# A change to a kernel

A Trainium2 kernel in raw Bass. Each change is traced through the code before it is run; then its result is given, and at the end why.

## The inputs

From the reference program:

~~~python
kernel_name = 'mk_decoder_postln_d2_seqx_r4_80c7e3'
~~~

The reference program's inputs, by name, type and shape:

~~~text
x: float32 [8, 256, 256]
ctx_1024: float32 [8, 120, 256]
L0_attn_kernel: float32 [3, 16, 256, 64]
L0_attn_WO: float32 [1, 1024, 256]
L0_xattn_Wq: float32 [256, 256]
L0_xattn_bq: float32 [256]
L0_xattn_Wk: float32 [256, 256]
L0_xattn_bk: float32 [256]
L0_xattn_Wv: float32 [256, 256]
L0_xattn_bv: float32 [256]
L0_xattn_Wo: float32 [256, 256]
L0_xattn_bo: float32 [256]
L0_ffn_w_gate: float32 [1024, 256]
L0_ffn_w_up: float32 [1024, 256]
L0_ffn_w_down: float32 [256, 1024]
L1_attn_ln1_g: float32 [256]
L1_attn_ln1_b: float32 [256]
L1_attn_ln2_g: float32 [256]
L1_attn_ln2_b: float32 [256]
L1_attn_Wq: float32 [256, 256]
L1_attn_bq: float32 [256]
L1_attn_Wk: float32 [256, 256]
L1_attn_bk: float32 [256]
L1_attn_Wv: float32 [256, 256]
L1_attn_bv: float32 [256]
L1_attn_Wi: float32 [256, 1]
L1_attn_bi: float32 [1]
L1_attn_Wf: float32 [256, 1]
L1_attn_bf: float32 [1]
L1_attn_Wo: float32 [256, 256]
L1_attn_bo: float32 [256]
L1_attn_W1: float32 [256, 768]
L1_attn_b1: float32 [768]
L1_attn_W2: float32 [768, 256]
L1_attn_b2: float32 [256]
L1_xattn_Wq: float32 [256, 256]
L1_xattn_bq: float32 [256]
L1_xattn_Wk1: float32 [256, 256]
L1_xattn_bk1: float32 [256]
L1_xattn_Wk2: float32 [256, 256]
L1_xattn_bk2: float32 [256]
L1_xattn_Wv1: float32 [256, 256]
L1_xattn_bv1: float32 [256]
L1_xattn_Wv2: float32 [256, 256]
L1_xattn_bv2: float32 [256]
L1_xattn_Wo: float32 [256, 256]
L1_xattn_bo: float32 [256]
L1_xattn_g0: float32 [256]
L1_xattn_beta0: float32 [256]
L1_xattn_g1: float32 [256]
L1_xattn_beta1: float32 [256]
L1_ffn_cn_w1: float32 [256, 256]
L1_ffn_cn_b1: float32 [256]
L1_ffn_cn_w2: float32 [256, 128]
L1_ffn_cn_b2: float32 [128]
L1_ffn_cn_w3: float32 [128, 64]
L1_ffn_cn_b3: float32 [64]
L1_ffn_cn_w4: float32 [64, 1]
L1_ffn_cn_b4: float32 [1]
L1_ffn_gc_w1: float32 [256, 128]
L1_ffn_gc_b1: float32 [128]
L1_ffn_gc_w2: float32 [128, 64]
L1_ffn_gc_b2: float32 [64]
L1_ffn_gc_w3: float32 [64, 1]
L1_ffn_gc_b3: float32 [1]
L1_ffn_adaptive_range: float32 [1]
~~~

## The kernel

This version passes the check below. Parts that the changes do not touch are left out, as marked.

~~~python
from contextlib import ExitStack
import concourse.bass as bass
from concourse import mybir
ALU = mybir.AluOpType
ACT = mybir.ActivationFunctionType
AX = mybir.AxisListType
F32 = mybir.dt.float32
BF16 = mybir.dt.bfloat16
P = 128
EPS = 1e-5
MAGIC = 12582912.0
COL_NAMES = ["L0_xattn_bq", "L0_xattn_bk", "L1_attn_ln1_g", "L1_attn_ln1_b", "L1_attn_ln2_g",
             "L1_attn_ln2_b", "L1_attn_b1", "L1_xattn_bq", "L1_xattn_bk1", "L1_xattn_bk2",
             "L1_xattn_g0", "L1_xattn_beta0", "L1_ffn_cn_b1", "L1_ffn_cn_b2", "L1_ffn_gc_b1"]
ROW_NAMES = ["L0_xattn_bv", "L0_xattn_bo", "L1_attn_bv", "L1_attn_bo", "L1_attn_b2",
# ... lines 16 to 19 left out
    def __init__(self, sem, per, before=0, stride=1):
        self.sem, self.per, self.before, self.stride = sem, per, before, stride
    def at(self, it, k):
        return it * self.per + self.before + self.stride * (k - 1) + 1
def first_pass(it):
    return isinstance(it, int) and it == 0
def decoder(nc, I, out):
    x, ctx_in = I["x"], I["ctx_1024"]
    B, S, D = x.shape
    M = ctx_in.shape[1]
    H, DH0 = I["L0_attn_kernel"].shape[1], I["L0_attn_kernel"].shape[3]
    DH = D // H
    KD = D // P
    NB = 2
    NI = B // NB
    T = NB * S // P
    TS = S // P
    N = NB * S
    J = H * DH0 // P
    HC = P // DH
# ... lines 40 to 48 left out
    with ExitStack() as es:
        def sb(name, shape, dt=F32):
            return es.enter_context(nc.sbuf_tensor(name, shape, dt))
        def signal(name, per=1):
            return Signal(es.enter_context(nc.semaphore(name)), per)
        def signals(name, steps, each=1):
            sem = es.enter_context(nc.semaphore(name))
            return {n: Signal(sem, each * len(steps), each * i) for i, n in enumerate(steps)}
        def signal_rounds(name, steps, rounds=1):
            sem = es.enter_context(nc.semaphore(name))
            return [Signal(sem, rounds * len(steps), i, len(steps)) for i in range(len(steps))]
        PS = es.enter_context(nc.psum_tensor("PS", [P, 8, 512], F32))
        def bank(n):
            return PS[:, n, :]
# ... lines 63 to 65 left out
        TOKEN_X = (3, 6)
        ATTEND = (4, 5, 3, 6)
        SCORE_1 = (3, 4, 5, 6)
        MLP_OUT = (2, 1)
# ... lines 70 to 76 stand in the diff
        ident16 = sb("ident16", [P, P], BF16)
        upto = sb("upto", [P, S])
        ones = upto[:, P:2 * P]
        causal = sb("causal", [P, TS, S])
        head_mask = sb("head_mask", [P, HC])
        head_mask16 = sb("head_mask16", [P, HC])
        quarter_mask, quarter_mask16 = sb("quarter_mask", [P, HC // 2]), sb("quarter_mask16", [P, HC // 2])
# ... lines 84 to 88 left out
        def view(room, first, parts, shape, dt=F32):
            n = 1
            for d in shape:
                n *= d
            words = n if dt == F32 else n // 2
            flat = room[0:parts, first:first + words]
            flat = flat if dt == F32 else flat.bitcast(dt)
            names = ["abcde"[i] for i in range(len(shape))]
            return flat.rearrange("p (%s) -> p %s" % (" ".join(names), " ".join(names)),
                                  **dict(zip(names[1:], shape[1:])))
# ... lines 99 to 108 left out
        m_w = {n: view(late, 512 * i, P, [KD, D]) for i, n in enumerate(("Wv", "Wo"))}
        w1 = view(late, 1024, P, [KD, F1])
        w2 = view(late, 2560, P, [C1, D])
        c_w = {n: view(late, 4096 + 512 * i, P, [KD, D]) for i, n in enumerate(("Wq", "Wk1", "Wk2", "Wv1", "Wv2", "Wo"))}
# ... lines 113 to 115 left out
        wfi = sb("wfi", [P, KD, 2])
# ... lines 117 to 121 left out
        col, first = {}, 0
        for n in COL_NAMES:
            width = I[n].shape[0] // P
# ... lines 125 to 129 left out
        row = {n: rows[:, i, :] for i, n in enumerate(ROW_NAMES)}
        scalars = sb("scalars", [P, len(SCALAR_NAMES)])
        bfi, b4, gb3, reach = scalars[:, 0:2], scalars[:, 2:3], scalars[:, 3:4], scalars[:, 4:5]
# ... lines 133 to 139 left out
        xa = sb("xa", [P, T, D])
        ctx = sb("ctx", [M, NB, D])
        x3_room, xh_room, x5_room = sb("x3_room", [P, T * D]), sb("xh_room", [P, T * D]), sb("x5_room", [P, T * D])
        x1_room, x2_room = sb("x1_room", [P, T * D]), sb("x2_room", [P, T * D])
        xs = {"1": view(x1_room, 0, P, [T, D]), "2": view(x2_room, 0, P, [T, D])}
# ... lines 145 to 148 left out
        res = sb("res", [P, T, D])
        turned_a = sb("turned_a", [P, KD, N])
        x_t = view(x3_room, 0, P, [T, D])
        turned_x = sb("turned_x", [P, KD, N])
        V, Q, K, E, R = 0, 4096, 8192, 12288, 16384
        work = sb("work", [P, R + 2240])
# ... lines 155 to 177 left out
        mv = sb("mv", [P, T, 2])
        var = sb("var", [P, T])
        rstd = sb("rstd", [P, T])
        var_h, rstd_h = sb("var_h", [P, NB, 2, TS]), sb("rstd_h", [P, NB, 2, TS])
# ... lines 182 to 198 left out
        vm = view(work, E, P, [T, D + 1])
        om = view(work, E + 2052, P, [T, D])
        z_fi = sb("z_fi", [P, T, 2])
# ... lines 202 to 216 left out
        k1m = [view(x1_room, 544 * i, P, [2, 2, M]) for i in range(2)]
        HP = HC // 2
        nmax1 = sb("nmax1", [M, 2, HP, 2])
        sum1 = sb("sum1", [M, 2, HP, 2])
        inv1 = sb("inv1", [M, 2, HP, 2])
        e1 = view(work, E, M, [2, HP, 2, S])
# ... lines 223 to 228 stand in the diff
        x5_twisted = view(x2_room, 0, P, [T, D])
        h1 = view(work, E + 1024, P, [KD, N])
        h2 = view(work, E + 2048, P, [N])
        h3 = view(work, E + 2048 + N, G3, [N])
        tf = view(xh_room, 0, P, [NB, S])
        cpl = (view(xh_room, N, P, [NB, S]), view(work, R + 256, P, [NB, S]))
        mixed = view(work, R + 768, P, [NB, S])
# ... lines 236 to 249 left out
        got = {n: signal("got_" + n) for n in ("v0", "qk0", "o0", "x0", "ffn0", "ctx", "attn1", "x1", "ffn1",
# ... lines 251 to 260 left out
        w_scaled = signal("w_scaled")
        w_rounding = signal("w_rounding")
        w_rounded = signal("w_rounded")
# ... lines 264 to 270 stand in the diff
            sem = es.enter_context(nc.semaphore(name))
            return {n: Signal(sem, each, *places[n]) for n in steps}
        TAIL = {"z0": (10, 2), "z1": (11, 3), "5": (13, 2)}
        EARLY = {"1": (0, 1), "2": (2, 1), "3": (4, 1), "m": (6, 1), "4": (8, 1)}
        NORMS = {**EARLY, **TAIL, "out": (16, 1)}
# ... lines 276 to 282 stand in the diff
        q0_done, q0_kept = signal("q0_done", J), signal("q0_kept", J)
        k0_done, k0_kept = signal("k0_done", J), signal("k0_kept", J)
        U0 = J * NB
        s0_done, m0_done, p0_done = signal("s0_done", U0 * 2), signal("m0_done", U0 * 2), signal("p0_done", U0 * 2)
        i0_done, n0_done = signal("i0_done", U0), signal("n0_done", U0)
        t0_done = signal("t0_done", 2 * U0)
        t0_kept_v, t0_kept_a = signal("t0_kept_dve", U0), signal("t0_kept_act", U0)
        av0_done, o0_kept = signal("av0_done", U0), signal("o0_kept", J)
# ... lines 291 to 306 left out
        silu_done, hid_done = signal("silu_done", T), signal("hid_done", T)
        h_max, h_clip, h_inv, h_down, h_scale, h_tmp = signal_rounds(
            "h_steps", ("max", "clip", "inverse", "later scale", "scale", "rounding"), T)
        h_q = signal("h_q", T)
        hq_turned, hq_kept = signal("hq_turned", T), signal("hq_kept", T)
        y3_done = signal("y3_done", TS)
        vm_done, vm_kept = signal("vm_done", TS), signal("vm_kept", TS)
# ... lines 314 to 321 stand in the diff
        den_done, dinv_done, gated_done = signal("den_done", T), signal("dinv_done", T), signal("gated_done", T)
        xm_done = signal("xm_done", T)
        z1_done, z1_kept, lm_done, mt_done = (signal(n, C1) for n in ("z1_done", "z1_kept", "lm_done", "mt_done"))
        xr_part, xr_done = signal("xr_part"), signal("xr_done")
        y4_done = signal("y4_done", TS)
        GX = NB * KD
        q1_done, q1_kept = signal("q1_done", NB), signal("q1_kept", NB)
        s1_done, m1_done, p1_done = (signal(n, GX * HC) for n in ("s1_done", "m1_done", "p1_done"))
        i1_done, v1p_done, av1_done = (signal(n, 2 * GX) for n in ("i1_done", "v1p_done", "av1_done"))
        o1_kept = signal("o1_kept", GX)
        o1_turned = signal("o1_turned", TS)
# ... lines 333 to 338 stand in the diff
        hh1_kept, hh2_done, hh2_kept, hh3_done, hh3_kept = (
# ... lines 340 to 347 stand in the diff
        gg1_kept, gg2_kept, gg3_tanh = signal_rounds("gg_act_steps", ("gelu 1", "gelu 2", "tanh"), NB)
        base_done = signal("base_done", NB)
        N_CONST = 13
# ... lines 351 to 356 left out
        def load_x(sp, it):
            if not first_pass(it):
                sp.wait_ge(normed["1"].sem, normed["1"].at(it - 1, NB))
            sp.dma_start(xa[:, :, :], x[it * NB:(it + 1) * NB].rearrange("b (t p) d -> p (b t) d", p=P)).then_inc(x_in.sem, 16)
        def load_x_to_turn(sp, it):
            if not first_pass(it):
                sp.wait_ge(turned["xa"].sem, turned["xa"].at(it - 1, NB))
            if not (isinstance(it, int) and it < 2):
                sp.wait_ge(o1_kept.sem, o1_kept.at(it - 2, GX))
# ... lines 366 to 370 left out
        def store(sp, it):
            sp.wait_ge(normed["out"].sem, normed["out"].at(it, NB))
            sp.dma_start(out[it * NB:(it + 1) * NB].rearrange("b (t p) d -> p (b t) d", p=P), y[:, :, :]).then_inc(out_sent.sem, 16)
        @blk.sync
        def _(sp):
            load_x_to_turn(sp, 0)
            for n, w in ((2, wv0), (0, wq0), (1, wk0)):
                for k in range(KD):
                    sp.dma_start(w[:, k, :].rearrange("p (h d) -> p h d", h=H),
                                 I["L0_attn_kernel"][n, :, k * P:(k + 1) * P, :].rearrange("h p d -> p h d")
                                 ).then_inc(got["v0" if n == 2 else "qk0"].sem, 16)
# ... lines 382 to 384 left out
            for e in range(2):
                sp.dma_start(wo0[e * DH0:(e + 1) * DH0, :, :], wo[e]).then_inc(got["o0"].sem, 16)
            for n in xw_names:
                sp.dma_start(x0n[n][:, :, :], by_tile(I["L0_xattn_" + n], KD)).then_inc(got["x0"].sem, 16)
            for n, k in (("gate", C0), ("up", C0), ("down", KD)):
                sp.dma_start(wn[n][:, :, :], by_tile(I["L0_ffn_w_" + n], k)).then_inc(got["ffn0"].sem, 16)
# ... lines 391 to 393 left out
            for n in ("Wk1", "Wk2", "Wv1", "Wv2"):
                sp.dma_start(c_w[n][:, :, :], by_tile(I["L1_xattn_" + n], KD)).then_inc(got["ctx"].sem, 16)
            for n in ("Wv", "Wo"):
                sp.dma_start(m_w[n][:, :, :], by_tile(I["L1_attn_" + n], KD)).then_inc(got["attn1"].sem, 16)
            sp.dma_start(w1[:, :, :], by_tile(I["L1_attn_W1"], KD)).then_inc(got["attn1"].sem, 16)
            sp.dma_start(w2[:, :, :], by_tile(I["L1_attn_W2"], C1)).then_inc(got["attn1"].sem, 16)
            for e, n in enumerate(("Wf", "Wi")):
                for k in range(KD):
                    sp.dma_start(wfi[:, k, e:e + 1], I["L1_attn_" + n][k * P:(k + 1) * P, :]).then_inc(got["attn1"].sem, 16)
            for n in ("Wq", "Wo"):
                sp.dma_start(c_w[n][:, :, :], by_tile(I["L1_xattn_" + n], KD)).then_inc(got["x1"].sem, 16)
            for t, n, k in ((n_w1, "cn_w1", KD), (n_w2, "cn_w2", KD), (g_w1, "gc_w1", KD)):
                sp.dma_start(t[:, :, :], by_tile(I["L1_ffn_" + n], k)).then_inc(got["ffn1"].sem, 16)
            for t, n in ((n_w3, "cn_w3"), (n_w4, "cn_w4"), (g_w2, "gc_w2"), (g_w3, "gc_w3")):
                sp.dma_start(t[:, :], I["L1_ffn_" + n]).then_inc(got["ffn1"].sem, 16)
# ... lines 409 to 418 left out
        def _(pe):
            def turn(it, name, src, b):
                for c in range(KD):
                    for ts in range(TS):
                        mm = pe.transpose(bank(TURN_BANK[name][b])[:, c * S + ts * P:c * S + (ts + 1) * P],
                                          src[:, TS * b + ts, c * P:(c + 1) * P], ident[:, :])
                mm.then_inc(turned[name].sem, 1)
# ... lines 426 to 431 stand in the diff
                        mm = pe.matmul(bank(n)[:, c * S:(c + 1) * S], weight[:, k, c * P:(c + 1) * P],
                                       src[:, k, b * S:(b + 1) * S], start=(k == 0), stop=(k == KD - 1))
                return mm
            def project_batch(it, lhs, weight, kc, b, n):
                for t in range(TS * b, TS * b + TS):
                    mm = project_rows(it, lhs, weight, kc, D, t, n)
                return mm
# ... lines 439 to 443 left out
            def turn_cross_weights():
                pe.wait_ge(got["x0"].sem, 16 * len(xw_names))
# ... lines 446 to 453 left out
            def total_weights():
                pe.wait_ge(w_summed.sem, 3)
                pe.wait_ge(ctx_kept.sem, 1)
                pe.matmul(bank(7)[:, 0:3], ones[:, :], w_sum[:, :], start=True, stop=True).then_inc(w_totalled.sem, 1)
# ... lines 458 to 476 left out
                    pe.wait_ge(kept["xa"].sem, kept["xa"].at(it, NB))
# ... lines 478 to 492 left out
            def keys0(it, j):
                if j == 0:
                    pe.wait_ge(q0_kept.sem, q0_kept.at(it, J))
                elif j == 4:
                    pe.wait_ge(p1_done.sem, p1_done.at(it - 1, GX * HC))
                elif j == 6:
                    pe.wait_ge(gg3_tanh.sem, gg3_tanh.at(it - 1, NB))
                elif j == 7:
                    pe.wait_ge(summed["out"].sem, summed["out"].at(it - 1, 1))
                else:
                    pe.wait_ge(k0_kept.sem, k0_kept.at(it, min(j, 4)))
                for k in range(KD):
                    mm = pe.matmul(bank(KEY_FILL[j]), wk0[:, k, j * P:(j + 1) * P], turned_x[:, k, :],
                                   start=(k == 0), stop=(k == KD - 1))
                mm.then_inc(k0_done.sem, 1)
# ... lines 508 to 511 left out
                        pe.wait_ge(kept["xa"].sem, NB)
# ... lines 513 to 641 left out
                pe.wait_ge(kept["x1"].sem, kept["x1"].at(it, b + 1))
# ... lines 643 to 683 left out
                project_batch(it, oxt, x0w["Wo"], KD, b, TOKEN_X[b]).then_inc(yx_done.sem, 1)
# ... lines 685 to 700 left out
            def up(it, t):
                if t > 0:
                    pe.wait_ge(hid_done.sem, hid_done.at(it, t))
# ... lines 704 to 724 left out
            def gates(it, b):
                pe.wait_ge(kept["h"].sem, kept["h"].at(it, b + 1))
                for t in range(TS * b, TS * b + TS):
                    for k in range(KD):
# ... lines 729 to 734 stand in the diff
            def outputs_m(it, b):
                project_batch(it, turned_a, m_w["Wo"], KD, b, TOKEN_X[b]).then_inc(om_done.sem, 1)
            def decays(it):
                pe.wait_ge(lf_ready.sem, lf_ready.at(it, 1))
                for b in range(NB):
                    pe.wait_ge(fi_log.sem, fi_log.at(it, 1))
# ... lines 741 to 749 left out
            def attend_m(it):
                pe.wait_ge(vm_kept.sem, vm_kept.at(it, NB))
                for b in range(NB):
                    if b == 1:
                        pe.wait_ge(om_biased.sem, om_biased.at(it, NB))
# ... lines 755 to 760 left out
            def mlp1(it, u):
                b, c0 = u // (C1 // 2), 2 * (u % (C1 // 2))
                if c0 == 0:
                    pe.wait_ge(kept["m"].sem, kept["m"].at(it, b + 1))
# ... lines 765 to 773 left out
            def mlp2(it, b):
                pe.wait_ge(mt_done.sem, mt_done.at(it, C1 // 2 * (b + 1)))
                pe.wait_ge(v1_kept.sem, v1_kept.at(it, b + 1))
                project_batch(it, mt, w2, C1, b, MLP_OUT[b]).then_inc(y4_done.sem, 1)
            def queries_1(it, b):
                pe.wait_ge(kept["x4"].sem, kept["x4"].at(it, b + 1))
                project_columns(c_w["Wq"], b, QUERY_1[b], turned_a).then_inc(q1_done.sem, 1)
# ... lines 781 to 795 left out
            def weigh_1(it, m):
# ... lines 797 to 799 left out
                if g > 1:
                    pe.wait_ge(o1_kept.sem, o1_kept.at(it, g - 1))
# ... lines 802 to 806 left out
            def turn_back(it, b):
                pe.wait_ge(o1_kept.sem, o1_kept.at(it, KD * (b + 1)))
                for ts in range(TS):
                    for c in range(KD):
                        mm = pe.transpose(bank(BACK[b])[:, ts * D + c * P:ts * D + (c + 1) * P],
# ... lines 812 to 819 stand in the diff
            def net_1_twisted(it, b):
                for c in range(KD):
                    for k in range(KD):
                        weight = n_w1[:, 0, c * P:(c + 1) * P] if k == 0 else n_w1m[:, c * P:(c + 1) * P]
                        mm = pe.matmul(bank(TWISTED[b])[:, c * S:(c + 1) * S], weight,
                                       turned_a[:, 1 - k, b * S:(b + 1) * S], start=(k == 0), stop=(k == KD - 1))
# ... lines 826 to 840 left out
            def global_net_1(it, b, then):
                pe.wait_ge(kept["c0"].sem, kept["c0"].at(it, b + 1))
# ... lines 843 to 853 left out
            def coupled_ffn(it, then=None):
                for step in STEPS:
                    for b, r in step:
                        if r == 0:
                            pe.wait_ge(normed["5"].sem, normed["5"].at(it, b + 1))
# ... lines 859 to 892 left out
                    pe.wait_ge(kept["xa"].sem, kept["xa"].at(it, b))
# ... lines 894 to 924 left out
                        pe.wait_ge(kept["xa"].sem, kept["xa"].at(1, NB))
# ... lines 926 to 954 left out
            def ffn0(it, then=None):
# ... lines 956 to 980 left out
                if then is not None:
                    queries0(then, 2)
                down(it, 3)
# ... lines 984 to 995 stand in the diff
                outputs_m(it, 1)
                decays(it)
                if then is not None:
# ... lines 999 to 1010 left out
            def cross1(it, then=None):
# ... lines 1012 to 1015 left out
                for n in range(0, GX * HC, 2):
# ... lines 1017 to 1023 left out
                    if then is not None and n in (6, 10, 14):
                        keys0(then, (n - 6) // 4)
                    if n % HP == 2 and n > HP:
                        weigh_1(it, n // HP - 1)
# ... lines 1028 to 1053 stand in the diff
                cross1(it, then)
                coupled_ffn(it, then)
            pe.wait_ge(const_ready.sem, N_CONST)
            pe.wait_ge(zeroed.sem, N_ZEROED)
# ... lines 1058 to 1067 left out
        def _(act):
            def keep(it, name, b, scale=None, bias=None):
                n = TURN_BANK[name][b]
                act.wait_ge(turned[name].sem, turned[name].at(it, b + 1))
                if scale is None:
                    op = act.copy(turned_a[:, :, b * S:(b + 1) * S], bank(n).rearrange("p (c s) -> p c s", c=KD))
                else:
                    for c in range(KD):
                        op = act.activation(turned_a[:, c, b * S:(b + 1) * S], bank(n)[:, c * S:(c + 1) * S], ACT.Identity,
                                            scale=scale[:, c:c + 1], bias=bias[:, c:c + 1])
                op.then_inc(kept[name].sem, 1)
            def keep_queries(it, b, n, dst, bias, done, signal_kept):
                act.wait_ge(done.sem, done.at(it, b + 1))
                for c in range(KD):
                    op = act.activation(dst[:, c, b * S:(b + 1) * S], bank(n)[:, c * S:(c + 1) * S], ACT.Identity,
                                        bias=bias[:, c:c + 1])
# ... lines 1084 to 1114 left out
            def exp0(it, u):
                for hh in range(2):
# ... lines 1117 to 1119 left out
                    for st in range(TS):
                        op = act.activation(e0[:, u % 2, st, hh, :], bank(2 * (u % 2) + hh)[:, st * S:(st + 1) * S], ACT.Exp,
                                            bias=nmax0[:, u % 2, hh, st:st + 1], accum_out=sum0[:, u % 2, hh, st:st + 1])
# ... lines 1123 to 1177 left out
            def ffn0(it, then=None):
# ... lines 1179 to 1186 left out
                def silu_of(t):
                    act.wait_ge(gate_done.sem, gate_done.at(it, t + 1))
                    act.wait_ge(a_scales.sem, a_scales.at(it, t // 2 + 1))
                    if t > 1:
                        act.wait_ge(hid_done.sem, hid_done.at(it, t - 1))
# ... lines 1192 to 1218 left out
                keep_hidden(3)
                if then is not None:
                    keep_q0(then, 2)
# ... lines 1222 to 1229 stand in the diff
                    op = act.activation(k1[:, kv, c, :], bank(TOKEN_X[1])[:, c * NC:(c + 1) * NC], ACT.Identity,
# ... lines 1231 to 1240 stand in the diff
                act.activation(zl_fi[:, :, :], zl_fi[:, :, :], ACT.Ln, bias=1.0).then_inc(fi_ln.sem, 1)
                for hf in range(TS):
                    act.wait_ge(om_biased.sem, om_biased.at(it, hf + 1))
                    act.activation(om[:, 2 * hf:2 * hf + 2, :], om[:, 2 * hf:2 * hf + 2, :], ACT.Tanh, scale=0.5
                                   ).then_inc(om_kept.sem, 1)
                for b in range(NB):
                    act.wait_ge(expo_done.sem, expo_done.at(it, b + 1))
                    act.wait_ge(bias_ready.sem, bias_ready.at(it, 1))
                    for tt in range(TS):
                        op = act.activation(decay[:, b, tt, :], decay[:, b, tt, :], ACT.Exp,
                                            bias=bias_t[:, TS * b + tt:TS * b + tt + 1])
# ... lines 1252 to 1255 left out
                def square(u):
                    b, c0 = u // (C1 // 2), 2 * (u % (C1 // 2))
# ... lines 1258 to 1260 left out
                for u in range(C1):
                    c0 = 2 * (u % (C1 // 2))
# ... lines 1263 to 1274 left out
            def cross1(it, then=None):
# ... lines 1276 to 1279 left out
                for n in range(GX * HC):
# ... lines 1281 to 1293 left out
                    for kv in range(2):
                        op = act.activation(e1[:, par, r, kv, :], bank(SCORE_1[r])[0:M, kv * S:(kv + 1) * S], ACT.Exp,
                                            bias=nmax1[:, par, r, kv:kv + 1], accum_out=sum1[:, par, r, kv:kv + 1])
# ... lines 1297 to 1308 stand in the diff
            def coupled_ffn(it, then=None):
                def keep_c0(b):
                    n = TURN_BANK["c0"][b]
                    act.wait_ge(turned["c0"].sem, turned["c0"].at(it, b + 1))
                    for c in range(KD):
                        op = act.activation(turned_a[:, c, b * S:(b + 1) * S], bank(n)[:, c * S:(c + 1) * S], ACT.Identity,
                                            scale=sign[:, 0:1] if c == 0 else 1.0, accum_out=gsum[:, c, b:b + 1])
                    op.then_inc(kept["c0"].sem, 1)
                def gelu_1(r, b):
# ... lines 1318 to 1321 left out
                    for c in range(KD):
                        src = bank(HIDDEN[b])[:, c * S:(c + 1) * S] if r == 0 else z_now[:, b, c, :]
                        op = act.activation(h1[:, c, b * S:(b + 1) * S], src, ACT.Gelu,
                                            bias=col["L1_ffn_cn_b1"][:, c:c + 1])
                    op.then_inc(hh1_kept.sem, 1)
                def gelu_2(r, b):
                    act.wait_ge(hh2_done.sem, hh2_done.at(it, NB * r + b + 1))
                    act.activation(h2[:, b * S:(b + 1) * S], bank(3 + b)[:, 0:S], ACT.Gelu,
                                   bias=col["L1_ffn_cn_b2"][:, 0:1]).then_inc(hh2_kept.sem, 1)
# ... lines 1331 to 1368 left out
            act.dma_start(n_b3[:, :], I["L1_ffn_cn_b3"].rearrange("(p c) -> p c", c=1)).then_inc(got["cols"].sem, 16)
            act.dma_start(g_b2[:, :], I["L1_ffn_gc_b2"].rearrange("(p c) -> p c", c=1)).then_inc(got["cols"].sem, 16)
            act.dma_start(rows[:, :, :], I["rows"].partition_broadcast(P)).then_inc(got["rows"].sem, 16)
            act.dma_start(scalars[:, :], I["scalars"].partition_broadcast(P)).then_inc(got["rows"].sem, 16)
# ... lines 1373 to 1381 left out
            act.wait_ge(got["cols"].sem, 16 * N_COLS)
# ... lines 1383 to 1388 left out
        def _(dve):
            def norm_stats(it, name, src, b):
# ... lines 1391 to 1400 left out
                if name == "3":
                    dve.tensor_scalar(var_h[:, b, 0, :], mv[:, h, 1], 1.0 + EPS, EPS * EPS, ALU.mult, ALU.add)
                    dve.tensor_scalar(var_h[:, b, 1, :], mv[:, h, 1], EPS, None, ALU.add).then_inc(var_ready[name].sem, 1)
                else:
                    dve.tensor_scalar(var[:, h], mv[:, h, 1], EPS, None, ALU.add).then_inc(var_ready[name].sem, 1)
            def apply_norm(it, name, src, dst, b):
                dve.wait_ge(rstd_ready[name].sem, rstd_ready[name].at(it, b + 1))
# ... lines 1408 to 1419 stand in the diff
            def of(tile):
                return lambda t: tile[:, t, :]
            def halfbank(first, hf):
                return bank(first + hf).rearrange("p (t d) -> p t d", t=2)
            def tokens_of(n):
                return bank(n).rearrange("p (t d) -> p t d", t=2)
            def pair(tile, hf):
                return tile[:, 2 * hf:2 * hf + 2, :]
            def broad(v):
                return v[:, :].unsqueeze(1).to_broadcast([P, 2, D])
            def sum_weight(i, n):
                if i == 0:
                    dve.wait_ge(got["ffn0"].sem, 16 * 3)
# ... lines 1433 to 1439 left out
            def round_weight(i, n, step):
# ... lines 1441 to 1444 left out
                elif step == 1:
                    dve.wait_ge(w_rounding.sem, 2 * i + 1)
                    dve.tensor_scalar(flat, flat, MAGIC, 1.0, ALU.subtract, ALU.min).then_inc(w_rounding.sem, 1)
# ... lines 1448 to 1450 left out
            def keep_input(it, b):
                dve.wait_ge(turned["xa"].sem, turned["xa"].at(it, b + 1))
                dve.tensor_copy(turned_x[:, :, b * S:(b + 1) * S], bank(7).rearrange("p (c s) -> p c s", c=KD)
                                ).then_inc(kept["xa"].sem, 1)
# ... lines 1455 to 1517 left out
            def cross0(it):
# ... lines 1519 to 1584 left out
                for t in range(T):
# ... lines 1586 to 1590 left out
                    dve.scalar_tensor_tensor(out=hid[:, t % 2, :], in0=PS[:, 0:2, :].rearrange("p a b -> p (a b)"),
                                             scalar=up_scale[:, one], in1=silu[:, t % 2, :], op0=ALU.mult, op1=ALU.mult
                                             ).then_inc(hid_done.sem, 1)
                    dve.wait_ge(hid_done.sem, hid_done.at(it, t + 1))
# ... lines 1595 to 1607 left out
                if first_pass(it):
                    dve.wait_ge(got["ffn1"].sem, 16 * 7)
                    dve.tensor_scalar(n_w1[64:128, 0, :], n_w1[64:128, 0, :], -1.0, None, ALU.mult).then_inc(small_ready.sem, 1)
# ... lines 1611 to 1616 stand in the diff
                    for t in range(TS * b, TS * b + TS):
                        op = dve.scalar_tensor_tensor(out=res[:, t, :], in0=bank(TOKEN_X[b])[:, (t % 2) * D:(t % 2 + 1) * D],
                                                      scalar=down_scale[:, t:t + 1], in1=xs["2"][:, t, :],
# ... lines 1620 to 1632 stand in the diff
                dve.wait_ge(fi_abs.sem, fi_abs.at(it, 1))
                dve.tensor_scalar(z_fi[:, :, :], z_fi[:, :, :], 0.0, None, ALU.min).then_inc(fi_min.sem, 1)
# ... lines 1635 to 1645 stand in the diff
                dve.wait_ge(fi_min.sem, fi_min.at(it, 1))
                dve.tensor_tensor(log_fi[:, :, :], z_fi[:, :, :], zl_fi[:, :, :], ALU.subtract).then_inc(fi_log.sem, 1)
                dve.wait_ge(fi_log.sem, fi_log.at(it, 1))
                for t in range(T):
                    op = dve.tensor_scalar(lf_wide[:, t, :], ones[:, :], log_fi[:, t, 0:1], None, ALU.mult)
                op.then_inc(lf_ready.sem, 1)
# ... lines 1652 to 1654 left out
                dve.tensor_tensor(bias_t[:, :], log_fi[:, :, 1], bank(2)[:, 16:16 + T], ALU.subtract).then_inc(bias_ready.sem, 1)
# ... lines 1656 to 1659 left out
                for t in range(T):
                    dve.wait_ge(normed["3"].sem, normed["3"].at(it, t // TS + 1))
# ... lines 1662 to 1689 left out
                for b in range(NB):
                    dve.wait_ge(y4_done.sem, y4_done.at(it, b + 1))
                    dve.wait_ge(xr_done.sem, xr_done.at(it, 1))
                    dve.tensor_tensor(pair(res, b), tokens_of(MLP_OUT[b]), pair(xr, b), ALU.add).then_inc(summed["4"].sem, 1)
                    norm_summed(it, "4", b)
                    apply_norm(it, "4", of(res), xs["4"], b)
            def cross1(it):
# ... lines 1697 to 1709 left out
                def keep_o1(g):
                    b, c = g // KD, g % KD
                    dve.wait_ge(av1_done.sem, av1_done.at(it, 2 * g + 2))
                    dve.tensor_tensor(o1[:, c, b * S:(b + 1) * S], bank(2)[:, g % 2 * S:(g % 2 + 1) * S], q1[:, c, b * S:(b + 1) * S], ALU.add
                                      ).then_inc(o1_kept.sem, 1)
# ... lines 1715 to 1724 left out
                def scale_z0(b):
                    dve.wait_ge(z0g_done.sem, z0g_done.at(it, b + 1))
                    dve.wait_ge(rstd_ready["z0"].sem, rstd_ready["z0"].at(it, b + 1))
                    for t in range(TS * b, TS * b + TS):
                        op = dve.scalar_tensor_tensor(out=aff[:, t, :], in0=aff[:, t, :], scalar=rstd[:, t:t + 1],
                                                      in1=row["L1_xattn_beta0"], op0=ALU.mult, op1=ALU.add)
# ... lines 1731 to 1737 stand in the diff
                                             op0=ALU.max, op1=ALU.add).then_inc(summed["z1"].sem, 1)
                def centre_z1(b):
                    for t in range(TS * b, TS * b + TS):
                        op = dve.scalar_tensor_tensor(out=z1g[:, t, :], in0=res[:, t, :], scalar=mv[:, t, 0:1],
                                                      in1=row["L1_xattn_g1"], op0=ALU.subtract, op1=ALU.mult)
                    op.then_inc(z1g_done.sem, 1)
                def sum_5(b):
                    dve.wait_ge(x4b_done.sem, x4b_done.at(it, 1))
                    dve.wait_ge(z1g_done.sem, z1g_done.at(it, b + 1))
                    dve.wait_ge(rstd_ready["z1"].sem, rstd_ready["z1"].at(it, b + 1))
# ... lines 1748 to 1750 left out
                    op.then_inc(summed["5"].sem, 1)
# ... lines 1752 to 1785 left out
            def couple(it, r, b):
# ... lines 1787 to 1801 left out
                if r == 0:
                    plain, crossed = (bank(m[b]).rearrange("p (c s) -> p c s", c=KD) for m in (HIDDEN, TWISTED))
# ... lines 1804 to 1825 left out
            def sum_out(it, b):
# ... lines 1827 to 1846 left out
                op.then_inc(summed["out"].sem, 1)
# ... lines 1848 to 1853 left out
            dve.wait_ge(got["cols"].sem, 16 * N_COLS)
            dve.wait_ge(got["rows"].sem, 16 * N_ROWS)
# ... lines 1856 to 1875 left out
        def _(pool):
            def pause(k):
                pool.tensor_tensor(pool_pause[:, k % 2:k % 2 + 1], minus_half[:, 0:1], minus_half[:, 0:1], ALU.add)
            def rstd_of(it, name, b):
                h = slice(TS * b, TS * b + TS)
                pool.wait_ge(var_ready[name].sem, var_ready[name].at(it, b + 1))
                pool.tensor_tensor(rstd[:, h], var[:, h], minus_half[:, h], ALU.pow).then_inc(rstd_ready[name].sem, 1)
# ... lines 1883 to 1888 stand in the diff
                for u in range(U0):
                    pool.wait_ge(i0_done.sem, i0_done.at(it, u + 1))
                    pause(u)
# ... lines 1892 to 1907 left out
                pool.wait_ge(av0_done.sem, av0_done.at(it, U0))
# ... lines 1909 to 1912 left out
                pool.wait_ge(normed["1"].sem, normed["1"].at(it, NB))
                pool.wait_ge(y0_done.sem, y0_done.at(it, TS))
                pool.tensor_tensor(xb[:, :, :], xs["1"][:, :, :], row["L0_xattn_bo"][:, :].unsqueeze(1).to_broadcast([P, T, D]),
                                   ALU.add).then_inc(xb_done.sem, 1)
# ... lines 1917 to 1922 stand in the diff
                                       minus_half[:, 0:2 * TS].rearrange("p (e t) -> p e t", e=2), ALU.pow
                                       ).then_inc(rstd_ready["3"].sem, 1)
                    pool.wait_ge(rstd_ready["3"].sem, rstd_ready["3"].at(it, b + 1))
                    for t in range(TS * b, TS * b + TS):
                        op = pool.tensor_scalar(xs["3"][:, t, :], res[:, t, :], mv[:, t, 0:1], rstd_h[:, b, 1, t % TS:t % TS + 1],
                                                ALU.subtract, ALU.mult)
                    op.then_inc(normed["3"].sem, 1)
            def layer1(it):
                def mask_1(g):
                    b, c = g // KD, g % KD
                    if g > 1:
                        pool.wait_ge(s1_done.sem, s1_done.at(it, HC * (g - 1)))
# ... lines 1935 to 1942 left out
                pool.wait_ge(turned["m"].sem, turned["m"].at(it, NB))
# ... lines 1944 to 1946 left out
                pool.wait_ge(turned["x4"].sem, turned["x4"].at(it, NB))
# ... lines 1948 to 1957 left out
                for b in range(NB):
                    h = slice(TS * b, TS * b + TS)
                    pool.wait_ge(normed["5"].sem, normed["5"].at(it, b + 1))
# ... lines 1961 to 2043 left out
~~~

## The check

Each version is built for the chip and then run in the instruction-level simulator with its race detector on. The run must end, and the outputs must be finite and agree with the reference within bounds. A version can fail by a data race, a semaphore race, a deadlock, NaN or inf, wrong values, a read of memory that it has not written, or a refusal by the build. The simulator fills memory that was never written with NaN and refuses most reads of bytes that still belong to an earlier tile.

## Change 1, to the kernel above

~~~diff
--- before.py
+++ after.py
@@ -70,7 +70,7 @@
         QUERY_1 = (2, 0)
         BACK, OUT_1 = (0, 3), (1, 4)
         HIDDEN, TWISTED = (2, 6), (1, 0)
-        TURN_BANK = {"xa": (7, 7), "x1": (0, 1), "h": (0, 1), "m": (0, 1), "x4": (0, 1), "z0": (0, 0), "c0": (1, 0)}
+        TURN_BANK = {"xa": (7, 7), "x1": (0, 1), "h": (0, 1), "m": (0, 1), "x4": (0, 1), "c0": (1, 0)}
         VALUE_FILL = (7, 6, 7, 7, 7, 7, 7, 7)
         KEY_FILL = (7, 7, 7, 7, 5, 7, 5, 7)
         ident = sb("ident", [P, P])
@@ -223,6 +223,9 @@
         v1p = sb("v1p", [M, 2, HP, 2, 2, DH])
         o1 = view(xh_room, 0, P, [KD, N])
         aff = gated
+        norm_wide = {n: view(x1_room, 256 * i, P, [KD, P]) for i, n in enumerate(("L1_attn_ln1_b", "L1_xattn_beta0"))}
+        FOLDED = ((m_w["Wv"], D, "L1_attn_ln1_g", "L1_attn_ln1_b", 0), (m_w["Wo"], D, "L1_attn_ln1_g", "L1_attn_ln1_b", 1),
+                  (c_w["Wo"], D, "L1_xattn_g0", "L1_xattn_beta0", 4), (wfi, 2, "L1_attn_ln1_g", "L1_attn_ln1_b", 5))
         z1g = xs["z1"]
         z_now, z_twisted = view(work, E, P, [NB, KD, S]), view(work, E + 3072, P, [NB, KD, S])
         z_part = view(x1_room, 0, P, [NB, KD, S])
@@ -264,7 +267,7 @@
         prep16_turned = signal("prep16_turned")
         prep16_kept = signal("prep16_kept")
         signs_done = signal("signs_done")
-        TURNS = ("x1", "h", "m", "x4", "z0", "c0")
+        TURNS = ("x1", "h", "m", "x4", "c0")
         turned, kept = signals("turned", TURNS, NB), signals("turn_kept", TURNS, NB)
         turned["xa"], kept["xa"] = signal("xa_turned", NB), signal("xa_kept", NB)
         def signals_at(name, steps, each, places):
@@ -276,7 +279,6 @@
         stats, aggr, var_ready, rstd_ready = (signals_at(n, NORMS, 18, NORMS) for n in ("stats", "aggr", "var_ready", "rstd_ready"))
         APPLIED = {**EARLY, "z0": (10, 1), "5": (12, 1), "out": (14, 1)}
         normed = signals_at("normed", APPLIED, 16, APPLIED)
-        normed["h"] = signal("normed_h", NB)
         SUMS = {"1": (0, 1), "2": (2, 1), "3": (4, 1), "4": (6, 1), "z1": (8, 2), "5": (9, 2), "out": (12, 1)}
         summed = signals_at("summed", SUMS, 14, SUMS)
         v0_done, v0_kept = signal("v0_done", 2 * T), signal("v0_kept", 2 * T)
@@ -314,8 +316,8 @@
         om_done, om_biased, om_kept = signal("om_done", TS), signal("om_biased", TS), signal("om_kept", TS)
         fi_done = signal("fi_done", NB)
         fi_exp, fi_ln = signal_rounds("fi_act_steps", ("exp", "ln"))
-        fi_z, fi_abs, fi_min, fi_log, lf_ready, bias_ready = signal_rounds(
-            "fi_dve_steps", ("z", "abs z", "min(z, 0)", "log sigmoid", "log f in columns", "bias"))
+        fi_scaled, fi_z, fi_abs, fi_min, fi_log, lf_ready, bias_ready = signal_rounds(
+            "fi_dve_steps", ("scaled z", "z", "abs z", "min(z, 0)", "log sigmoid", "log f in columns", "bias"))
         frow_done, fcol_done = signal("frow_done", NB), signal("fcol_done")
         expo_done, decay_done = signal("expo_done", NB), signal("decay_done", NB)
         am_done = signal("am_done", T)
@@ -333,6 +335,9 @@
         z0g_done = signal("z0g_done", NB)
         y5_done, y5_biased = signal("y5_done", TS), signal("y5_biased", TS)
         x4b_done, z1g_done = signal("x4b_done"), signal("z1g_done", NB)
+        folded = signal("folded")
+        wide_ready, fold_scaled = signals_at("fold_pool", ("wide", "scaled"), 6, {"wide": (0, 1), "scaled": (2, 1)}).values()
+        fold_done, fold_meaned = signals_at("fold_pe", ("done", "meaned"), 8, {"done": (0, 1), "meaned": (4, 1)}).values()
         x5_twist_done = signal("x5_twist_done", NB)
         CB = CYCLES * NB
         hh1_done, hh1x_done = signal("hh1_done", NB), signal("hh1x_done", NB)
@@ -340,8 +345,8 @@
             signal(n, CB) for n in ("hh1_kept", "hh2_done", "hh2_kept", "hh3_done", "hh3_kept"))
         tf_done, tf_tanh, cpl_done = (signal(n, CB) for n in ("tf_done", "tf_tanh", "cpl_done"))
         z_scaled, z_ready = signal("z_scaled", CB), signal("z_ready", CB - NB)
-        z_freed, mix_product, mix_ready = signal("z_freed", NB), signal("mix_product", NB), signal("mix_ready", NB)
-        mix_plain = signal("mix_plain", NB)
+        z_freed = signal("z_freed", NB)
+        mix_product, mix_plain, mix_ready = signal_rounds("mix_steps", ("product", "plain", "ready"), NB)
         coef_kept, coef_crossed, coef_ready, x5_scaled = signal_rounds("coef_steps", ("kept", "crossed", "ready", "x5 scaled"), NB)
         final_turned = signal("final_turned", NB)
         gg1_done, gg2_done, gg3_done = signal_rounds("gg_pe_steps", ("layer 1", "layer 2", "layer 3"), NB)
@@ -426,6 +431,9 @@
             def turn_normed(it, name, src, b):
                 pe.wait_ge(normed[{"x1": "1", "x4": "4"}.get(name, name)].sem, normed[{"x1": "1", "x4": "4"}.get(name, name)].at(it, b + 1))
                 turn(it, name, src, b)
+            def turn_sum3(it, b):
+                pe.wait_ge(summed["3"].sem, summed["3"].at(it, b + 1))
+                turn(it, "h", res, b)
             def project_columns(weight, b, n, src):
                 for c in range(KD):
                     for k in range(KD):
@@ -729,6 +737,20 @@
                         mm = pe.matmul(bank(2)[:, 2 * t:2 * t + 2], turned_a[:, k, t * P:(t + 1) * P], wfi[:, k, :],
                                        start=(k == 0), stop=(k == KD - 1))
                 mm.then_inc(fi_done.sem, 1)
+            def fold_norms():
+                pe.wait_ge(got["attn1"].sem, 16 * (4 + 2 * KD))
+                pe.wait_ge(got["x1"].sem, 16 * 2)
+                pe.wait_ge(wide_ready.sem, wide_ready.at(0, 2))
+                pe.wait_ge(hid_done.sem, hid_done.at(0, T))
+                for weight, width, gain, offset, n in FOLDED:
+                    for k in range(KD):
+                        mm = pe.matmul(bank(n)[:, 0:width], norm_wide[offset][:, k, :], weight[:, k, :], start=(k == 0), stop=(k == KD - 1))
+                    mm.then_inc(fold_done.sem, 1)
+                for i, (weight, width, gain, offset, n) in enumerate(FOLDED):
+                    pe.wait_ge(fold_scaled.sem, fold_scaled.at(0, i + 1))
+                    for k in range(KD):
+                        mm = pe.matmul(bank(n)[:, D:D + width], ones, weight[:, k, :], start=(k == 0), stop=(k == KD - 1))
+                    mm.then_inc(fold_meaned.sem, 1)
             def values_m(it, b):
                 pe.wait_ge(hid_done.sem, hid_done.at(it, T))
                 project_batch(it, turned_a, m_w["Wv"], KD, b, 4 + b).then_inc(vm_done.sem, 1)
@@ -812,8 +834,8 @@
                                           o1[:, c, b * S + ts * P:b * S + (ts + 1) * P], ident[:, :])
                 mm.then_inc(o1_turned.sem, 1)
             def out_1(it, b):
-                pe.wait_ge(kept["z0"].sem, kept["z0"].at(it, b + 1))
-                project_batch(it, turned_a, c_w["Wo"], KD, b, OUT_1[b]).then_inc(y5_done.sem, 1)
+                pe.wait_ge(o1_kept.sem, o1_kept.at(it, KD * (b + 1)))
+                project_batch(it, o1, c_w["Wo"], KD, b, OUT_1[b]).then_inc(y5_done.sem, 1)
             def net_1(it, b):
                 pe.wait_ge(kept["c0"].sem, kept["c0"].at(it, b + 1))
                 project_columns(n_w1, b, HIDDEN[b], turned_a).then_inc(hh1_done.sem, 1)
@@ -984,12 +1006,12 @@
                 if then is not None:
                     queries0(then, 3)
             def attn1(it, then=None):
-                turn_normed(it, "h", xs["h"], 0)
+                turn_sum3(it, 0)
                 gates(it, 0)
                 values_m(it, 0)
                 if then is not None:
                     queries0(then, 4)
-                turn_normed(it, "h", xs["h"], 1)
+                turn_sum3(it, 1)
                 gates(it, 1)
                 outputs_m(it, 0)
                 values_m(it, 1)
@@ -1028,26 +1050,20 @@
                     if n == GX // 2 * HC + 4:
                         turn_back(it, 0)
                     if n == GX // 2 * HC + 8:
-                        turn_normed(it, "z0", aff, 0)
-                    if n == GX // 2 * HC + 12:
                         out_1(it, 0)
                 weigh_1(it, 2 * GX - 1)
                 turn_back(it, 1)
-                if then is not None:
-                    keys0(then, 3)
-                turn_normed(it, "z0", aff, 1)
-                if then is not None:
-                    keys0(then, 4)
                 out_1(it, 1)
                 if then is not None:
-                    keys0(then, 5)
+                    for j in (3, 4, 5):
+                        keys0(then, j)
             def one_pass(it, last=None, then=None):
                 attn0(it, last, then)
                 cross0(it, then)
                 ffn0(it, then)
                 if first_pass(it):
-                    pe.wait_ge(got["attn1"].sem, 16 * (4 + 2 * KD))
-                    pe.wait_ge(got["x1"].sem, 16 * 2)
+                    fold_norms()
+                    pe.wait_ge(folded.sem, len(FOLDED))
                     pe.wait_ge(got["ffn1"].sem, 16 * 7)
                     pe.wait_ge(small_ready.sem, N_SMALL)
                 attn1(it, then)
@@ -1222,8 +1238,6 @@
                 load_table(ACT.Exp)
                 if then is not None:
                     keep_q0(then, 3)
-            def keep_h(it, b):
-                keep(it, "h", b, col["L1_attn_ln1_g"], col["L1_attn_ln1_b"])
             def context_keys(it, kv):
                 act.wait_ge(k1_done.sem, k1_done.at(it, kv + 1))
                 for c in range(KD):
@@ -1231,10 +1245,10 @@
                                         bias=col["L1_xattn_bk%d" % (kv + 1)][:, c:c + 1])
                 op.then_inc(k1_kept.sem, 1)
             def attn1(it, then=None):
-                keep_h(it, 0)
+                keep(it, "h", 0)
                 if then is not None:
                     keep_q0(then, 4)
-                keep_h(it, 1)
+                keep(it, "h", 1)
                 act.wait_ge(fi_abs.sem, fi_abs.at(it, 1))
                 act.activation(zl_fi[:, :, :], za_fi[:, :, :], ACT.Exp, scale=-1.0).then_inc(fi_exp.sem, 1)
                 act.wait_ge(fi_exp.sem, fi_exp.at(it, 1))
@@ -1297,12 +1311,9 @@
                     op.then_inc(p1_done.sem, 1)
                     if then is not None and n in (7, 11, 15):
                         keep_k0(then, (n - 7) // 4)
-                    if n == GX // 2 * HC + 10:
-                        keep(it, "z0", 0)
                 load_table(ACT.Gelu)
                 if then is not None:
                     keep_k0(then, 3)
-                keep(it, "z0", 1)
                 if then is not None:
                     keep_k0(then, 4)
                     keep_k0(then, 5)
@@ -1408,12 +1419,6 @@
                 for t in range(TS * b, TS * b + TS):
                     op = dve.tensor_scalar(dst[:, t, :], src(t), mv[:, t, 0:1], rstd[:, t:t + 1], ALU.subtract, ALU.mult)
                 op.then_inc(normed[name].sem, 1)
-            def apply_h(it, b):
-                dve.wait_ge(rstd_ready["3"].sem, rstd_ready["3"].at(it, b + 1))
-                for t in range(TS * b, TS * b + TS):
-                    op = dve.tensor_scalar(xs["h"][:, t, :], res[:, t, :], mv[:, t, 0:1], rstd_h[:, b, 0, t % TS:t % TS + 1],
-                                           ALU.subtract, ALU.mult)
-                op.then_inc(normed["h"].sem, 1)
             def norm_summed(it, name, b):
                 dve.wait_ge(summed[name].sem, summed[name].at(it, b + 1))
                 norm_stats(it, name, of(res), b)
@@ -1611,6 +1616,13 @@
                     dve.tensor_scalar(g_w1[64:128, 0, :], g_w1[64:128, 0, :], -1.0, None, ALU.mult).then_inc(small_ready.sem, 1)
                     dve.tensor_scalar(n_w1m[:, :], n_w1[:, 1, :], -1.0, None, ALU.mult).then_inc(small_ready.sem, 1)
                     dve.tensor_scalar(n_w4_wide[:, :], ones[0:G3, :], n_w4[:, 0:1], None, ALU.mult).then_inc(small_ready.sem, 1)
+                    for i, ((weight, width, gain, offset, n), bias) in enumerate(
+                            zip(FOLDED, (row["L1_attn_bv"], row["L1_attn_bo"], row["L1_xattn_bo"], bfi))):
+                        dve.wait_ge(fold_meaned.sem, fold_meaned.at(0, i + 1))
+                        for k in range(KD):
+                            dve.scalar_tensor_tensor(out=weight[:, k, :], in0=bank(n)[:, D:D + width], scalar=-1.0 / D,
+                                                     in1=weight[:, k, :], op0=ALU.mult, op1=ALU.add)
+                        dve.tensor_tensor(bias, bias, bank(n)[:, 0:width], ALU.add).then_inc(folded.sem, 1)
                 dve.wait_ge(h_down.sem, h_down.at(it, T))
                 for b in range(NB):
                     dve.wait_ge(y3_done.sem, y3_done.at(it, b + 1))
@@ -1620,13 +1632,17 @@
                                                       op0=ALU.mult, op1=ALU.add)
                     op.then_inc(summed["3"].sem, 1)
                     norm_summed(it, "3", b)
-                    apply_h(it, b)
                 if not first_pass(it):
                     dve.wait_ge(out_sent.sem, out_sent.per * it)
             def attn1(it):
                 dve.wait_ge(fi_done.sem, fi_done.at(it, NB))
-                dve.tensor_tensor(z_fi[:, :, :], bank(2)[:, 0:2 * T].rearrange("p (t e) -> p t e", e=2),
-                                  bfi[:, :].unsqueeze(1).to_broadcast([P, T, 2]), ALU.add).then_inc(fi_z.sem, 1)
+                dve.wait_ge(rstd_ready["3"].sem, rstd_ready["3"].at(it, NB))
+                dve.tensor_tensor(z_fi[:, :, :].rearrange("p (b t) e -> p b t e", b=NB),
+                                  bank(2)[:, 0:2 * T].rearrange("p (b t e) -> p b t e", b=NB, e=2),
+                                  rstd_h[:, :, 0, :].unsqueeze(3).to_broadcast([P, NB, TS, 2]), ALU.mult).then_inc(fi_scaled.sem, 1)
+                dve.wait_ge(fi_scaled.sem, fi_scaled.at(it, 1))
+                dve.tensor_tensor(z_fi[:, :, :], z_fi[:, :, :], bfi[:, :].unsqueeze(1).to_broadcast([P, T, 2]), ALU.add
+                                  ).then_inc(fi_z.sem, 1)
                 dve.wait_ge(fi_z.sem, fi_z.at(it, 1))
                 dve.scalar_tensor_tensor(out=za_fi[:, :, :], in0=z_fi[:, :, :], scalar=-1.0, in1=z_fi[:, :, :],
                                          op0=ALU.mult, op1=ALU.max).then_inc(fi_abs.sem, 1)
@@ -1635,11 +1651,18 @@
                 dve.memset(vm[:, :, D:D + 1], 1.0)
                 def keep_vm(hf):
                     dve.wait_ge(vm_done.sem, vm_done.at(it, hf + 1))
-                    dve.tensor_tensor(vm[:, 2 * hf:2 * hf + 2, 0:D], halfbank(4, hf), broad(row["L1_attn_bv"]), ALU.add
-                                      ).then_inc(vm_kept.sem, 1)
+                    for ts in range(TS):
+                        op = dve.scalar_tensor_tensor(out=vm[:, TS * hf + ts, 0:D], in0=halfbank(4, hf)[:, ts, :],
+                                                      scalar=rstd_h[:, hf, 0, ts:ts + 1], in1=row["L1_attn_bv"],
+                                                      op0=ALU.mult, op1=ALU.add)
+                    op.then_inc(vm_kept.sem, 1)
                 def bias_om(hf):
                     dve.wait_ge(om_done.sem, om_done.at(it, hf + 1))
-                    dve.tensor_tensor(pair(om, hf), tokens_of(TOKEN_X[hf]), broad(row["L1_attn_bo"]), ALU.add).then_inc(om_biased.sem, 1)
+                    for ts in range(TS):
+                        op = dve.scalar_tensor_tensor(out=om[:, TS * hf + ts, :], in0=tokens_of(TOKEN_X[hf])[:, ts, :],
+                                                      scalar=rstd_h[:, hf, 0, ts:ts + 1], in1=row["L1_attn_bo"],
+                                                      op0=ALU.mult, op1=ALU.add)
+                    op.then_inc(om_biased.sem, 1)
                 keep_vm(0)
                 bias_om(0)
                 dve.wait_ge(fi_ln.sem, fi_ln.at(it, 1))
@@ -1731,7 +1754,12 @@
                     op.then_inc(normed["z0"].sem, 1)
                 def sum_z1(b):
                     dve.wait_ge(y5_done.sem, y5_done.at(it, b + 1))
-                    dve.tensor_tensor(pair(res, b), tokens_of(OUT_1[b]), broad(row["L1_xattn_bo"]), ALU.add).then_inc(y5_biased.sem, 1)
+                    dve.wait_ge(rstd_ready["z0"].sem, rstd_ready["z0"].at(it, b + 1))
+                    for ts in range(TS):
+                        op = dve.scalar_tensor_tensor(out=res[:, TS * b + ts, :], in0=tokens_of(OUT_1[b])[:, ts, :],
+                                                      scalar=rstd[:, TS * b + ts:TS * b + ts + 1], in1=row["L1_xattn_bo"],
+                                                      op0=ALU.mult, op1=ALU.add)
+                    op.then_inc(y5_biased.sem, 1)
                     dve.wait_ge(y5_biased.sem, y5_biased.at(it, b + 1))
                     dve.wait_ge(normed["z0"].sem, normed["z0"].at(it, b + 1))
                     dve.scalar_tensor_tensor(out=pair(res, b), in0=pair(res, b), scalar=0.0, in1=pair(aff, b),
@@ -1883,6 +1911,17 @@
             def rstds_of(it, name):
                 for b in range(NB):
                     rstd_of(it, name, b)
+            def fold_gains():
+                pool.wait_ge(turned["x1"].sem, turned["x1"].at(0, NB))
+                for offset in ("L1_attn_ln1_b", "L1_xattn_beta0"):
+                    for k in range(KD):
+                        op = pool.tensor_scalar(norm_wide[offset][:, k, :], ones, col[offset][:, k:k + 1], 1.0, ALU.mult, ALU.mult)
+                    op.then_inc(wide_ready.sem, 1)
+                for i, (weight, width, gain, offset, n) in enumerate(FOLDED):
+                    pool.wait_ge(fold_done.sem, fold_done.at(0, i + 1))
+                    for k in range(KD):
+                        op = pool.tensor_scalar(weight[:, k, :], weight[:, k, :], col[gain][:, k:k + 1], 1.0, ALU.mult, ALU.mult)
+                    op.then_inc(fold_scaled.sem, 1)
             def layer0(it, last=None):
                 if last is not None:
                     rstd_of(last, "out", 0)
@@ -1917,6 +1956,8 @@
                 mask_x(2)
                 mask_x(3)
                 rstds_of(it, "2")
+                if first_pass(it):
+                    fold_gains()
                 for b in range(NB):
                     pool.wait_ge(var_ready["3"].sem, var_ready["3"].at(it, b + 1))
                     pool.tensor_tensor(rstd_h[:, b, :, :], var_h[:, b, :, :],
~~~

### Trace

1. Inventory, in diff order.
- TURN_BANK and TURNS lose "z0".
- norm_wide adds two [KD,P] views in x1_room (words 0-255, 256-511). FOLDED lists m_w Wv and Wo, c_w Wo and wfi on banks 0, 1, 4, 5.
- normed["h"] is removed. fi_scaled joins fi_dve_steps.
- folded, fold_pool and fold_pe are new semaphores; the three mix signals share mix_steps.
- PE: turn_sum3 transposes res into banks 0/1; fold_norms is new; out_1 reads o1; the z0 turns go; keys0 3, 4, 5 follow out_1.
- ACT: keep h becomes a plain copy; the z0 keeps go.
- DVE: apply_h goes; fold arithmetic is added; z_fi, vm, om and res are scaled by rstd.
- Pool: fold_gains is added after rstds_of(it, "2").

2. Is the algebra right? The old h was (res - mean)·rstd·g + b. Then h@W + bias = rstd·((res - mean)@gW) + (b@W + bias). Subtracting each column's mean from gW gives res@W' = (res - mean)@gW. The code's `ones` matmul sums gW over both k, and `scalar=-1.0 / D` with op1 add subtracts the mean. The offset matmul has `norm_wide[offset][:, k, :]` as stationary, holding b of row p in every column, so every output partition gets b@W, and it runs before the gain scaling. The rstd is `rstd_h[:, b, 0, ...]`, the one apply_h used. For z0 the gain g0, offset beta0 and rstd match what aff receives in centre_z0 and scale_z0. The values agree.

3. Do the fold semaphores count right? fold_pool: wide has place (0,1), two increments, so `wide_ready.at(0, 2)` = 2; scaled has (2,1), so `at(0, i+1)` = 3, 4, 5, 6; only Pool increments. fold_pe: done 1..4, meaned 5..8, only PE. folded reaches 4, and PE waits `len(FOLDED)` = 4. Each value has one meaning.

4. Can the fold deadlock? Pool waits turned["x1"] at (0,2), long past. PE needs the loads, wide = 2 and hid_done at T. DVE increments hid_done in its T loop before the fold lines. DVE then waits fold_meaned, which needs Pool's scaling, which needs fold_done. Nothing in that ring waits for summed["3"] or var_ready["3"]: Pool's fold stands before the loop over var_ready["3"], and PE's before turn_sum3. The attn1 and x1 loads are issued on SP before ffn1, and DVE already waited `got["ffn1"]` there. The ring opens.

5. Who owns the norm_wide bytes? They lie over xs["1"]. PE's transposes are covered by turned["x1"]; Pool's own read into xb signals xb_done, which DVE waits for before sum 2; that wait and any DVE use toward sum 2 precede var_ready["2"], which rstds_of waited for. Pool writes all 256 words of each view before wide_ready. k1m and z_part are later tenants, and Pool passes fold_done 4 before anything of layer 1. The gain columns came by DMA: DVE waited got["cols"] before normed["1"], which reaches Pool through turned["x1"]. Ordered.

6. PSUM in the fold. First groups write columns 0:width, second groups D:D+width; with two D-column tokens per bank, D = 256 fits 512. The second start=True clears bits, not the finished data of the first group, as the Trainium skill's PSUM page states. DVE reads bank n only after meaned for it, while PE is on another bank, so no collision. Before the fold, banks 0 and 1 hold up output, read by the time of hid_done T; values_m used that same wait for banks 4 and 5, and silu precedes hid. The bank of queries0(then, 3) is left out and cannot be checked here. After the fold, PE waits folded = 4 before turning into bank 0.

7. Weight and bias hazards. PE reads raw weight, Pool scales after fold_done i+1, PE reads scaled after fold_scaled, DVE centres after fold_meaned, PE uses it after folded. Bias is written and later read by DVE itself: DVE order alone would not settle that, but keep_vm waits vm_done, whose matmuls follow PE's wait on folded. The same chain runs through om_done, fi_done and y5_done.

8. res turned directly. `pe.wait_ge(summed["3"].sem, ...at(it, b + 1))` follows the write for that batch. Next writer is DVE's attention sum (xm_done), after am_done, which lies past kept["h"] and the gates. Pool and DVE only read it before that write. Banks 0/1 on later passes were emptied before summed["3"].

9. z_fi. The pattern (b t e) = 2·2·2 over 8 columns of bank 2 has three free dims; rstd_h[:, :, 0, :] has steps 4, 1 and 0. One input is PSUM and one SBUF, legal for VectorE. The wait on rstd_ready["3"] at NB covers both batches for z_fi, vm and om. fi_scaled is waited on before the bias add, so the same-engine read is held. Position 1 of seven matches program order.

10. out_1 without the z0 turn. Batch 0 waits o1_kept 2, batch 1 waits 4. o1 is [KD,N], so `lhs[:, k, t*P...]` has turned_a's shape. Does anyone overwrite xh_room early? tf and cpl do; tf comes after tf_done, a PE increment behind out_1(it, 1) in program order. Where xs["z1"] lives is left out; rstd and summed places put batch 0's z1 before batch 1's sum, so a z1 inside xh_room would already have threatened turn_back(1). Banks: OUT_1 = 1 and 4. o1_kept 4 implies every av1, hence p1, so score bank 4 is read out. turn_back(1) in bank 3 is alike.

11. sum_z1 scales by rstd after rstd_ready["z0"]; TAIL gives 11 and 13 for it, 12 and 14 for z1, so rstd rows of z1 come only after var_ready from these sums. Then y5_biased is waited on before the in-place max.

12. keys0. j=3 waits k0_kept 3 on bank 7, j=4 waits p1_done on bank 5, j=5 waits k0_kept 4 on bank 7. ACT runs keep_k0 3, 4, 5 in order and no longer needs z0 between them. No cycle.

13. mix_steps expects product, plain, ready per batch: values 1, 2, 3 then 4, 5, 6. The increments are in unprinted lines; the old separate semaphores do not show whether one engine issues all three. Nothing printed contradicts it.

14. Weighing: no fault is found in the printed lines. The riskiest new access is norm_wide over xs["1"], closed by `pool.wait_ge(turned["x1"].sem, turned["x1"].at(0, NB))` with var_ready["2"] behind it. Residual doubt is the order of the mix increments, the query bank before the fold, and the place of xs["z1"]. The forecast is a pass.

Verdict before the run: it passes the check (chance of passing: 79 in 100).

### Result

The version passed the check. It also gave the right result on a Trainium2 chip.

## Why change 1 passed

A near version failed with a data race:

~~~text
RaceCondition: Single-core race (core 0)
WRITE(work) without proper synchronization with prior op WRITE(work) which is Pool instruction #133, but this WRITE is only synchronized with Pool instructions through #132.
Prior Instruction I-11403 :  PL TensorScalarPtr wait:S[av0_done]>=16 out=[dt.float32@work_set+12288:[[18624, 128], [1, 128]]] in=[dt.float32@upto_set+128:[[256, 128], [1, 128]], dt.float32@cols_set+6:[[32, 128], [1, 1]], 1] op0=AluOpType.mult reverse0=False op1=AluOpType.mult reverse1=False apply_transpose=False is_tensor_scalar_addr=False is_scalar_tensor_tensor=False is_tensor_tensor_scan=False negate_second_output=False 
[cut]
~~~

From that version to this one:

~~~diff
--- before.py
+++ after.py
@@ -224,5 +224,5 @@
         o1 = view(xh_room, 0, P, [KD, N])
         aff = gated
-        norm_wide = {n: view(work, E + 256 * i, P, [KD, P]) for i, n in enumerate(("L1_attn_ln1_b", "L1_xattn_beta0"))}
+        norm_wide = {n: view(x1_room, 256 * i, P, [KD, P]) for i, n in enumerate(("L1_attn_ln1_b", "L1_xattn_beta0"))}
         FOLDED = ((m_w["Wv"], D, "L1_attn_ln1_g", "L1_attn_ln1_b", 0), (m_w["Wo"], D, "L1_attn_ln1_g", "L1_attn_ln1_b", 1),
                   (c_w["Wo"], D, "L1_xattn_g0", "L1_xattn_beta0", 4), (wfi, 2, "L1_attn_ln1_g", "L1_attn_ln1_b", 5))
@@ -1913,5 +1913,5 @@
                     rstd_of(it, name, b)
             def fold_gains():
-                pool.wait_ge(av0_done.sem, av0_done.at(0, U0))
+                pool.wait_ge(turned["x1"].sem, turned["x1"].at(0, NB))
                 for offset in ("L1_attn_ln1_b", "L1_xattn_beta0"):
                     for k in range(KD):
~~~

The riskiest place is the memory that `fold_gains` borrows for `norm_wide`. Pool calls it right after `rstds_of(it, "2")`, while other engines go on with `ffn0`.

The passing version uses `view(x1_room, 256 * i, P, [KD, P])`. That room held `xs["1"]`. `pool.wait_ge(turned["x1"].sem, turned["x1"].at(0, NB))` covers PE's transposes, and Pool's own `xb` read is covered by `xb_done`, which DVE waits for before sum 2 and so before `var_ready["2"]`, which `rstds_of` waited for. The printed later tenants are `k1m` and `z_part`, both of layer 1. PE must wait on `wide_ready` and finish the offset matmuls, and `folded` holds it back from `attn1`.

The near version placed the views at `work`, word E = 12288, behind `av0_done`. The message names Pool's TensorScalarPtr writing `work_set+12288`, with `wait:S[av0_done]>=16`, as the prior write. A later write to `work` was ordered only through Pool #132, not #133. #132 is likely the second `rstd_of` for "2", and the unnamed writer likely an `ffn0` scratch buffer. Its place in `work` is left out. `av0_done` can speak only for earlier users; it does not make later writers wait for Pool.

The deciding rule comes from the message: two writes to the same bytes by different engines need a synchronization reaching the earlier one.

The trace in hindsight. The forecast was right. Step 5 decided it, and step 14 named `norm_wide`, the views that the near version placed wrongly.

Step 11 is false: "12 and 14 for z1". `"z1": (11, 3)` gives 12 and 15; 14 is the first of "5". Its conclusion about the rstd rows stands.

Left-out lines carry step 5 (DVE use toward sum 2), step 6 (the query bank and the gate banks), step 10 (the place of `xs["z1"]`) and step 13 (the issuer of the mix signals). The pass settles these doubts for the checker; the chip run gave the right result.

To carry over. When a one-time setup step borrows a room, check the next writer of those words as well as the last reader: a wait before the borrowing says nothing about who may write while it lasts.
